# Conv block: reordered tensor-engine stages (hidden layer, output projection, attention products, query product), with matching moves on the vector and scalar engines

A Trainium2 kernel in raw Bass, reviewed for correctness before it was run.

## The reference

~~~python
import numpy as np
import jax
import jax.numpy as jnp
def _softmax(x, axis=-1):
    return jax.nn.softmax(x, axis=axis)
def _gelu(x):
    return jax.nn.gelu(x, approximate=True)
def _silu(x):
    return jax.nn.silu(x)
def _sigmoid(x):
    return jax.nn.sigmoid(x)
def _layernorm(x, axis=-1, eps=1e-05):
    m = jnp.mean(x, axis=axis, keepdims=True)
    v = jnp.var(x, axis=axis, keepdims=True)
    return (x - m) / jnp.sqrt(v + eps)
def _scatter_add(tgt, idx, src, axis=0):
    return tgt.at[idx].add(src)
def _segment_sum(src, seg, n):
    return jax.ops.segment_sum(src, seg, n)
kernel_name = 'mk_conv_attn_hybrid_d2_conv_nchw384_r4_2e5aeb'
def setup_inputs(seed: int=0):
    np.random.seed(seed)
    _w = jnp.asarray
    def _rec_inputs():
        import jax
        import jax.numpy as jnp
        _gk = jax.random.key(seed)
        x = -0.0004039 + 1 * jax.random.normal(jax.random.fold_in(_gk, 1), (32, 96, 32, 32), jnp.float32)
        return x
    x = _rec_inputs()
    def _L0_conv_setup():
        import math
        import jax, jax.numpy as jnp
        import numpy as np
        C = 96
        NH = 8
        HD = C // NH
        HIDDEN = int(C * 4.0)
        EPS = 1e-05
        key = jax.random.key(seed)
        ks = jax.random.split(key, 8)
        s = 0.02
        return {'x': jax.random.normal(ks[0], (32, C, 32, 32), dtype=jnp.float32), 'qkv_w': jax.random.normal(ks[1], (C, 3 * C), dtype=jnp.float32) * s, 'proj_w': jax.random.normal(ks[2], (C, C), dtype=jnp.float32) * s, 'proj_b': jnp.zeros((C,), dtype=jnp.float32), 'ln_g': jnp.ones((C,), dtype=jnp.float32), 'ln_b': jnp.zeros((C,), dtype=jnp.float32), 'fc1_w': jax.random.normal(ks[3], (C, HIDDEN), dtype=jnp.float32) * s, 'fc1_b': jnp.zeros((HIDDEN,), dtype=jnp.float32), 'fc2_w': jax.random.normal(ks[4], (HIDDEN, C), dtype=jnp.float32) * s, 'fc2_b': jnp.zeros((C,), dtype=jnp.float32)}
    _L0_conv_all = _L0_conv_setup()
    _L0_conv_in = {k: v for k, v in _L0_conv_all.items() if k in ('qkv_w', 'proj_w', 'proj_b', 'ln_g', 'ln_b', 'fc1_w', 'fc1_b', 'fc2_w', 'fc2_b')}
    del _L0_conv_all
    def _L1_attn_setup():
        import jax, jax.numpy as jnp
        import numpy as np
        N_HEADS = 6
        key = jax.random.key(seed)
        ks = jax.random.split(key, 5)
        B, T, C = (32, 64, 96)
        s = 0.02
        return {'x': jax.random.normal(ks[0], (B, T, C), jnp.float32), 'Wk': jax.random.normal(ks[1], (C, C), jnp.float32) * s, 'Wq': jax.random.normal(ks[2], (C, C), jnp.float32) * s, 'Wv': jax.random.normal(ks[3], (C, C), jnp.float32) * s, 'Wp': jax.random.normal(ks[4], (C, C), jnp.float32) * s, 'bp': jnp.zeros((C,), jnp.float32)}
    _L1_attn_all = _L1_attn_setup()
    _L1_attn_in = {k: v for k, v in _L1_attn_all.items() if k in ('Wk', 'Wq', 'Wv', 'Wp', 'bp')}
    del _L1_attn_all
    def _L1_ffn_setup():
        import jax, jax.numpy as jnp
        import numpy as np
        NUM_GROUPS = 5
        EPS = 1e-05
        QB = 128.0
        def _binarize_weights_groupwise(W):
            n_out = W.shape[0]
            gs = n_out // NUM_GROUPS
            Wb = jnp.zeros_like(W)
            for g in range(NUM_GROUPS):
                wg = W[g * gs:(g + 1) * gs]
                z = wg - wg.mean()
                ste = z + jax.lax.stop_gradient(jnp.sign(z) - z)
                Wb = Wb.at[g * gs:(g + 1) * gs].set(ste)
            return Wb
        def _quantize_activations_groupwise(x):
            n = x.shape[0]
            gs = n // NUM_GROUPS
            xq = jnp.zeros_like(x)
            for g in range(NUM_GROUPS):
                ag = x[g * gs:(g + 1) * gs]
                gamma = jnp.max(jnp.abs(ag))
                xq = xq.at[g * gs:(g + 1) * gs].set(jnp.clip(ag * QB / (gamma + EPS), -QB + EPS, QB - EPS))
            return xq
        def _bitlinear(x, W, b):
            Wb = _binarize_weights_groupwise(W)
            y = jnp.einsum('btc,oc->bto', x, Wb) + b
            return _quantize_activations_groupwise(y)
        key = jax.random.key(seed)
        k1, k2, k3, k4, k5 = jax.random.split(key, 5)
        B, T, C = (10, 512, 96)
        H = 4 * C
        lim1 = 1.0 / np.sqrt(C)
        lim2 = 1.0 / np.sqrt(H)
        x = jax.random.normal(k1, (B, T, C), dtype=jnp.float32)
        W1 = jax.random.uniform(k2, (H, C), minval=-lim1, maxval=lim1, dtype=jnp.float32)
        b1 = jax.random.uniform(k3, (H,), minval=-lim1, maxval=lim1, dtype=jnp.float32)
        W2 = jax.random.uniform(k4, (C, H), minval=-lim2, maxval=lim2, dtype=jnp.float32)
        b2 = jax.random.uniform(k5, (C,), minval=-lim2, maxval=lim2, dtype=jnp.float32)
        return {'x': x, 'W1': W1, 'b1': b1, 'W2': W2, 'b2': b2}
    _L1_ffn_all = _L1_ffn_setup()
    _L1_ffn_in = {k: v for k, v in _L1_ffn_all.items() if k in ('W1', 'b1', 'W2', 'b2')}
    del _L1_ffn_all
    return {'x': x, 'L0_conv_qkv_w': _L0_conv_in['qkv_w'], 'L0_conv_proj_w': _L0_conv_in['proj_w'], 'L0_conv_proj_b': _L0_conv_in['proj_b'], 'L0_conv_ln_g': _L0_conv_in['ln_g'], 'L0_conv_ln_b': _L0_conv_in['ln_b'], 'L0_conv_fc1_w': _L0_conv_in['fc1_w'], 'L0_conv_fc1_b': _L0_conv_in['fc1_b'], 'L0_conv_fc2_w': _L0_conv_in['fc2_w'], 'L0_conv_fc2_b': _L0_conv_in['fc2_b'], 'L1_attn_Wk': _L1_attn_in['Wk'], 'L1_attn_Wq': _L1_attn_in['Wq'], 'L1_attn_Wv': _L1_attn_in['Wv'], 'L1_attn_Wp': _L1_attn_in['Wp'], 'L1_attn_bp': _L1_attn_in['bp'], 'L1_ffn_W1': _L1_ffn_in['W1'], 'L1_ffn_b1': _L1_ffn_in['b1'], 'L1_ffn_W2': _L1_ffn_in['W2'], 'L1_ffn_b2': _L1_ffn_in['b2']}
def reference(x, L0_conv_qkv_w, L0_conv_proj_w, L0_conv_proj_b, L0_conv_ln_g, L0_conv_ln_b, L0_conv_fc1_w, L0_conv_fc1_b, L0_conv_fc2_w, L0_conv_fc2_b, L1_attn_Wk, L1_attn_Wq, L1_attn_Wv, L1_attn_Wp, L1_attn_bp, L1_ffn_W1, L1_ffn_b1, L1_ffn_W2, L1_ffn_b2):
    import jax
    import jax.numpy as jnp
    def _L0_conv_ref(x, qkv_w, proj_w, proj_b, ln_g, ln_b, fc1_w, fc1_b, fc2_w, fc2_b):
        import math
        import jax, jax.numpy as jnp
        import numpy as np
        C = 96
        NH = 8
        HD = C // NH
        HIDDEN = int(C * 4.0)
        EPS = 1e-05
        B, Cc, H, W = x.shape
        L = H * W
        xs = jnp.transpose(x, (0, 2, 3, 1)).reshape(B, L, Cc)
        mu = jnp.mean(xs, axis=-1, keepdims=True)
        var = jnp.mean((xs - mu) ** 2, axis=-1, keepdims=True)
        xn = (xs - mu) / jnp.sqrt(var + EPS) * ln_g + ln_b
        mid = jax.nn.silu(xn @ fc1_w + fc1_b) @ fc2_w + fc2_b
        mid = mid.reshape(B, L, NH, HD).transpose(0, 2, 1, 3)
        qkv = (xs @ qkv_w).reshape(B, L, 3, NH, HD).transpose(2, 0, 3, 1, 4)
        q, k, v = (qkv[0], qkv[1], qkv[2])
        q = q / jnp.linalg.norm(q, axis=-1, keepdims=True)
        k = k / jnp.linalg.norm(k, axis=-1, keepdims=True)
        attn = jnp.einsum('bhld,bhle->bhde', k, v)
        o = 0.5 * v + 1.0 / math.pi * jnp.einsum('bhld,bhde->bhle', q, attn)
        o = o / jnp.linalg.norm(o, axis=-1, keepdims=True)
        o = o + mid
        o = o.transpose(0, 2, 1, 3).reshape(B, L, Cc)
        o = o @ proj_w + proj_b
        return jnp.transpose(o, (0, 2, 1)).reshape(B, Cc, H, W)
    def _L1_attn_ref(x, Wk, Wq, Wv, Wp, bp):
        import jax, jax.numpy as jnp
        import numpy as np
        N_HEADS = 6
        B, T, C = x.shape
        H = N_HEADS
        hs = C // H
        k = (x @ Wk).reshape(B, H, T, hs)
        q = (x @ Wq).reshape(B, H, T, hs)
        v = (x @ Wv).reshape(B, H, T, hs)
        scale = C ** (-0.5)
        wei = jnp.einsum('bhtd,bhsd->bhts', q, k) * scale
        mask = jnp.tril(jnp.ones((T, T), dtype=bool))
        wei = jnp.where(mask, wei, -jnp.inf)
        wei = jax.nn.softmax(wei, axis=-1)
        out = jnp.einsum('bhts,bhsd->bhtd', wei, v).reshape(B, T, C)
        return out @ Wp + bp
    def _L1_ffn_ref(x, W1, b1, W2, b2):
        import jax, jax.numpy as jnp
        import numpy as np
        NUM_GROUPS = 5
        EPS = 1e-05
        QB = 128.0
        def _binarize_weights_groupwise(W):
            n_out = W.shape[0]
            gs = n_out // NUM_GROUPS
            Wb = jnp.zeros_like(W)
            for g in range(NUM_GROUPS):
                wg = W[g * gs:(g + 1) * gs]
                z = wg - wg.mean()
                ste = z + jax.lax.stop_gradient(jnp.sign(z) - z)
                Wb = Wb.at[g * gs:(g + 1) * gs].set(ste)
            return Wb
        def _quantize_activations_groupwise(x):
            n = x.shape[0]
            gs = n // NUM_GROUPS
            xq = jnp.zeros_like(x)
            for g in range(NUM_GROUPS):
                ag = x[g * gs:(g + 1) * gs]
                gamma = jnp.max(jnp.abs(ag))
                xq = xq.at[g * gs:(g + 1) * gs].set(jnp.clip(ag * QB / (gamma + EPS), -QB + EPS, QB - EPS))
            return xq
        def _bitlinear(x, W, b):
            Wb = _binarize_weights_groupwise(W)
            y = jnp.einsum('btc,oc->bto', x, Wb) + b
            return _quantize_activations_groupwise(y)
        h = _bitlinear(x, W1, b1)
        h = jax.nn.gelu(h, approximate=False)
        out = _bitlinear(h, W2, b2)
        return out
    def _gn(v, G=32, eps=1e-05):
        B_, C_, H_, W_ = v.shape
        g = v.reshape(B_, G, C_ // G, H_, W_)
        m = jnp.mean(g, axis=(2, 3, 4), keepdims=True)
        s = jnp.var(g, axis=(2, 3, 4), keepdims=True)
        return ((g - m) / jnp.sqrt(s + eps)).reshape(v.shape)
    def _ln_c(v, eps=1e-06):
        m = jnp.mean(v, axis=1, keepdims=True)
        s = jnp.var(v, axis=1, keepdims=True)
        return (v - m) / jnp.sqrt(s + eps)
    def _ln_t(v, eps=1e-05):
        m = jnp.mean(v, axis=-1, keepdims=True)
        s = jnp.var(v, axis=-1, keepdims=True)
        return (v - m) / jnp.sqrt(s + eps)
    def _to_tokens(v):
        B_, C_, H_, W_ = v.shape
        return v.reshape(B_, C_, H_ * W_).transpose(0, 2, 1)
    def _from_tokens(t, like):
        B_, C_, H_, W_ = like.shape
        return t.transpose(0, 2, 1).reshape(B_, C_, H_, W_)
    x = x + _L0_conv_ref(_gn(x), L0_conv_qkv_w, L0_conv_proj_w, L0_conv_proj_b, L0_conv_ln_g, L0_conv_ln_b, L0_conv_fc1_w, L0_conv_fc1_b, L0_conv_fc2_w, L0_conv_fc2_b)
    t = _to_tokens(x)
    t = t + _L1_attn_ref(_ln_t(t), L1_attn_Wk, L1_attn_Wq, L1_attn_Wv, L1_attn_Wp, L1_attn_bp)
    t = t + _L1_ffn_ref(_ln_t(t), L1_ffn_W1, L1_ffn_b1, L1_ffn_W2, L1_ffn_b2)
    x = _from_tokens(t, x)
    return x
_drawn_inputs = setup_inputs
def setup_inputs(seed=0):
    import zlib
    import numpy as np
    out = dict(_drawn_inputs(seed))
    spreads = {'L0_conv_proj_b': (0.0, 0.1),
     'L0_conv_ln_g': (1.0, 0.6),
     'L0_conv_ln_b': (0.0, 0.8),
     'L0_conv_fc1_b': (0.0, 0.8),
     'L0_conv_fc2_b': (0.0, 0.395),
     'L1_attn_bp': (0.0, 0.1)}
    factors = {'L0_conv_fc1_w': 6.614,
     'L0_conv_fc2_w': 5.674,
     'L1_attn_Wk': 8.0,
     'L1_attn_Wq': 8.0,
     'L1_attn_Wv': 8.0,
     'L1_attn_Wp': 8.0,
     'L1_ffn_b1': 8.0,
     'L1_ffn_b2': 8.0}
    for name, (base, spread) in spreads.items():
        noise = np.random.default_rng([zlib.crc32(name.encode()), seed]).standard_normal(out[name].shape)
        drawn = base * np.exp(spread * noise) if base else spread * noise
        out[name] = jnp.asarray(drawn.astype(out[name].dtype))
    for name, factor in factors.items():
        out[name] = (out[name] * factor).astype(out[name].dtype)
    return out
~~~

## The kernel before

This version passed the check below.

Parts that the change does not touch are left out, as marked.

~~~python
import concourse.bass as bass
from concourse import mybir
from contextlib import ExitStack
import math
FP32 = mybir.dt.float32
BF16 = mybir.dt.bfloat16
U32 = mybir.dt.uint32
ALU = mybir.AluOpType
ACT = mybir.ActivationFunctionType
AX = mybir.AxisListType
BATCH, C, SIDE = 32, 96, 32
L = SIDE * SIDE
P = 128
TILES = L // P
BANK = 512
HIDDEN = 4 * C
CHUNKS = HIDDEN // P
GN_CH = C // 32
LIN_HEADS, LIN_DIM = 8, C // 8
HEADS, HD = 6, C // 6
ROWS = L * C // HD
NHEADS = BATCH * HEADS
PW = 3 * HD // 2
PACK = PW + HD + PW
STACK = 6 * HD
GROUPS = 5
GB = BATCH // GROUPS
QB, QEPS = 128.0, 1e-5
NEG = -1.0e30
def _bcast(ap, axis, n):
# ... lines 31 to 33 left out
    return ap.broadcast_to(shape)
def _above(sem_wait, sem, value):
    if not isinstance(value, int) or value > 0:
        sem_wait(sem, value)
def _constants(nc, ctx):
    def sb(name, shape, dt=FP32):
        return ctx.enter_context(nc.sbuf_tensor(name, shape, dt))
# ... lines 41 to 63 left out
def prepare(nc, w, A):
    ctx = ExitStack()
    with ctx:
        def sb(name, shape, dt=FP32):
            return ctx.enter_context(nc.sbuf_tensor(name, shape, dt))
        def sem(name):
            return ctx.enter_context(nc.semaphore(name))
# ... lines 71 to 96 left out
        bank = [ctx.enter_context(nc.psum_tensor(f"prep{i}", [P, BANK], FP32)) for i in range(8)]
# ... lines 98 to 120 left out
        NLOADS = len(loads)
        MADE = 16
        with nc.Block() as block:
# ... lines 124 to 209 left out
            def _(pe):
# ... lines 211 to 229 left out
                pe.matmul(bank[1][0:C, 0:GROUPS], ones1[:, 0:C], s1[:, :], start=True, stop=True)
                pe.matmul(bank[2][:, 0:GROUPS], ones2[:, :], sp2[:, :], start=True, stop=True).then_inc(products, 1)
def _pipeline(eng, body, items, stages, unroll):
    first = -(-(stages + 2) // unroll) * unroll
# ... lines 234 to 242 left out
    for i in range(last, items + stages - 1):
        peeled(i)
def _dmas(lap, slot, back, slots):
    return (lap + ((slot - back) // slots + 1)) * 16
def conv_block(nc, w, x_in, x1, rows):
    with ExitStack() as ctx:
        def sb(name, shape, dt=FP32):
            return ctx.enter_context(nc.sbuf_tensor("cb_" + name, shape, dt))
        def sem(name):
            return ctx.enter_context(nc.semaphore("cb_" + name))
        X = sb("x", [C, 2, L])
        XR = sb("x_again", [C, 2, L])
        X1 = sb("x1", [C, 2, L])
        XS = sb("xs", [C, 2, L])
        STATS = sb("stats", [C, 2, 6])
        MV = sb("mean_var", [C, 4])
        GS = sb("group_stats", [C, 4])
        GV = sb("group_var", [C, 3])
        QKV = sb("qkv", [P, 2, TILES, 4 * C])
        SQ = sb("squares", [P, TILES, 3 * C])
        NS = sb("norm_sums", [P, TILES, 16])
        NR = sb("norm_roots", [P, 2, TILES, 16])
        VS = sb("var_sums", [P, TILES])
        VR = sb("var_roots", [P, TILES])
        KR = sb("k_scale", [P, TILES, 8])
        XRS = sb("x_scale", [P, TILES])
        KH = sb("k_hat", [P, 2, TILES, C])
        XN = sb("xn", [P, 2, TILES, C])
        QV = sb("q_norm_v", [P, 2, TILES, C])
        O = sb("o", [P, TILES, C])
        OSQ = sb("o_squares", [P, TILES, C])
        OS = sb("o_sums", [P, TILES * 8])
        OR = sb("o_roots", [P, TILES * 8])
        OI = sb("o_scale", [P, TILES * 8])
        OH = sb("o_hat", [P, TILES, C])
        AM = sb("attn_matrix", [C, C])
        MM = sb("query_matrix", [C, C])
        XNT = sb("xn_t", [C, L])
        OHT = sb("o_hat_t", [C, L])
        HT = sb("hidden_t", [P, 2, CHUNKS, L])
        AQKV = sb("a_qkv", [P, 2, TILES, 3 * C])
        ASQ = sb("a_squares", [P, TILES, C])
        AVS = sb("a_var_sums", [P, TILES])
        AVR = sb("a_var_roots", [P, TILES])
        ASC = sb("a_scale", [P, 2, TILES])
        AQK = sb("a_qk", [P, TILES * HEADS, 2, HD])
        AR1 = sb("a_rest", [P, TILES * HEADS, 2, HD])
        PK = sb("packed", [P, 2, TILES * HEADS, PACK], U32)
        def part(slot, n):
            return PK[:, slot, :, :].bitcast(BF16).rearrange("p r (m d) -> p r m d", d=HD)[:, :, n:n + 6:5, :]
        pq, pt, pf, po = (ctx.enter_context(nc.psum_tensor("cb_ps_" + n, [P, 2 * BANK], FP32))
                          for n in ("qkv", "turn", "hidden", "out"))
        KV, M_, G_ = po[0:C, 0:C], po[0:C, C:2 * C], po[0:C, 2 * C:2 * C + 3]
# ... lines 296 to 304 left out
        S = {n: sem(n) for n in names}
        def halves(ps):
            return ps[:, :].rearrange("p (a n) -> p a n", a=2)[:, :, 0:4 * C]
        with nc.Block() as block:
            @block.sync
            def _(sp):
                def body(i, r, lap, on):
                    if on(0):
                        _above(sp.wait_ge, S["xs_ready"], i - 1)
                        sp.dma_start(X[:, r, :], x_in[i]).then_inc(x_loaded[r], 16)
                    if on(3):
                        _above(sp.wait_ge, S["x1_ready"], i - 4)
                        sp.dma_start(XR[:, (r + 1) % 2, :], x_in[i - 3]).then_inc(xr_loaded[(r + 1) % 2], 16)
                    if on(4):
                        sp.wait_ge(S["x1_ready"], i - 3)
                        sp.dma_start(x1[i - 4], X1[:, r, :]).then_inc(x1_stored[r], 16)
                    if on(7):
                        sp.wait_ge(S["low_ready"], i - 6)
# ... lines 323 to 326 left out
                for r in range(2):
                    sp.wait_ge(x1_stored[r], 16 * (BATCH // 2))
                    sp.wait_ge(rows_stored[r], 16 * (BATCH // 2))
            @block.vector
            def _(dve):
                def body(i, r, lap, on):
                    q = (r + 1) % 2
                    if on(5):
                        dve.wait_ge(S["a_copied"], TILES * (i - 4))
                        dve.tensor_reduce(AVS[:, :], ASQ[:, :, :], AX.X, ALU.add).then_inc(S["a_sums"], 1)
                    if on(0):
                        dve.wait_ge(x_loaded[r], _dmas(lap, r, 0, 2))
                        for a in range(2):
                            dve.bn_stats(STATS[:, a, :], X[:, r, a * BANK:(a + 1) * BANK]).then_inc(S["bn_parts"], 1)
                        dve.wait_ge(S["bn_parts"], 2 * i + 2)
                        _above(dve.wait_ge, S["g_done"], i)
                    if on(2):
                        dve.wait_ge(S["kv_done"], i - 1)
                        dve.tensor_tensor(AM[:, :], KV, w["head_blocks"][:, :], ALU.mult).then_inc(S["a_ready"], 1)
                    if on(0):
                        dve.bn_aggr(MV[:, 0:2], STATS[:, :, :]).then_inc(S["bn_done"], 1)
                        dve.wait_ge(S["bn_done"], i + 1)
                        dve.scalar_tensor_tensor(out=MV[:, 2:3], in0=MV[:, 0:1], scalar=MV[:, 0:1], in1=MV[:, 1:2],
                                                 op0=ALU.mult, op1=ALU.add).then_inc(S["mv_ready"], 1)
                    if on(3):
                        dve.wait_ge(S["o_squares"], i - 2)
                        dve.tensor_reduce(OS[:, :], OSQ[:, :, :].rearrange("p t (h d) -> p (t h) d", d=LIN_DIM),
                                          AX.X, ALU.add).then_inc(S["o_sums"], 1)
                        dve.wait_ge(S["o_roots"], i - 2)
                        _above(dve.wait_ge, S["ohat_ready"], i - 3)
                        dve.reciprocal(OI[:, :], OR[:, :]).then_inc(S["o_scale"], 1)
                    if on(0):
# ... lines 359 to 363 left out
                    if on(2):
                        dve.wait_ge(S["m_done"], i - 1)
                        dve.tensor_copy(MM[:, :], M_).then_inc(S["m_ready"], 1)
                    if on(5):
                        dve.wait_ge(S["a_roots"], i - 4)
                        _above(dve.wait_ge, S["v_ready"], i - 6)
                        dve.reciprocal(ASC[:, q, :], AVR[:, :]).then_inc(S["a_scale"], 1)
                        dve.wait_ge(S["a_scale"], i - 4)
                        _above(dve.wait_ge, S["rest_ready"], i - 5)
                        dve.tensor_tensor(AQK[:, :, :, :].rearrange("p (t j) s d -> p t (j s d)", j=HEADS),
                                          AQKV[:, q, :, 0:2 * C], _bcast(ASC[:, q, :], 2, 2 * C),
# ... lines 375 to 379 left out
                    if on(1):
                        dve.wait_ge(S["squares"], 2 * i)
                        dve.tensor_reduce(VS[:, :], SQ[:, :, 2 * C:3 * C], AX.X, ALU.add)
                        dve.tensor_reduce(NS[:, :, :],
                                          SQ[:, :, 0:2 * C].rearrange("p t (h d) -> p t h d", d=LIN_DIM),
                                          AX.X, ALU.add).then_inc(S["norm_sums"], 1)
                        dve.wait_ge(S["norm_roots"], 2 * i)
                        dve.reciprocal(XRS[:, :], VR[:, :]).then_inc(S["norm_scales"], 1)
                        dve.reciprocal(KR[:, :, :], NR[:, q, :, 8:16]).then_inc(S["norm_scales"], 1)
                        dve.wait_ge(S["norm_scales"], 2 * i)
                        dve.tensor_tensor(XN[:, q, :, :], QKV[:, q, :, 3 * C:4 * C], _bcast(XRS[:, :], 2, C),
                                          ALU.mult).then_inc(S["xn_ready"], 1)
                        dve.tensor_tensor(KH[:, q, :, :].rearrange("p t (h d) -> p t h d", d=LIN_DIM),
                                          QKV[:, q, :, C:2 * C].rearrange("p t (h d) -> p t h d", d=LIN_DIM),
                                          _bcast(KR[:, :, :], 3, LIN_DIM), ALU.mult).then_inc(S["khat_ready"], 1)
                    if on(2):
                        dve.wait_ge(S["u_done"], i - 1)
                        dve.wait_ge(S["qv_ready"], i - 1)
                        _above(dve.wait_ge, S["ohat_ready"], i - 2)
                        dve.scalar_tensor_tensor(out=O[:, :, :].rearrange("p (a t) c -> p a (t c)", a=2),
                                                 in0=QV[:, r, :, :].rearrange("p (a t) c -> p a (t c)", a=2),
                                                 scalar=0.5, in1=halves(pf), op0=ALU.mult,
                                                 op1=ALU.add).then_inc(S["o_ready"], 1)
                    if on(0):
                        dve.wait_ge(S["gn_std"], i + 1)
                        dve.reciprocal(GV[:, 2:3], GV[:, 1:2]).then_inc(S["gn_scale"], 1)
                        dve.wait_ge(S["gn_scale"], i + 1)
                        _above(dve.wait_ge, S["u_done"], i - 1)
                        dve.tensor_scalar(XS[:, r, :], X[:, r, :], GS[:, 0:1], GV[:, 2:3], ALU.subtract,
                                          ALU.mult).then_inc(S["xs_ready"], 1)
                    if on(3):
                        dve.wait_ge(S["out_done"], i - 2)
                        dve.wait_ge(xr_loaded[q], _dmas(lap, r, 3, 2))
                        _above(dve.wait_ge, x1_stored[q], _dmas(lap, r, 5, 2))
                        _above(dve.wait_ge, S["a_psum"], TILES * (i - 4))
                        dve.scalar_tensor_tensor(out=X1[:, q, :], in0=po[0:C, :], scalar=w["out_bias"][:, 0:1],
                                                 in1=XR[:, q, :], op0=ALU.add, op1=ALU.add).then_inc(S["x1_ready"], 1)
                _pipeline(dve, body, BATCH, 7, 2)
            @block.gpsimd
            def _(pool):
                def body(i, r, lap, on):
                    q = (r + 1) % 2
                    if on(3):
                        pool.wait_ge(S["o_scale"], i - 2)
                        _above(pool.wait_ge, S["oht_psum"], i - 3)
                        pool.tensor_tensor(OH[:, :, :].rearrange("p t (h d) -> p (t h) d", d=LIN_DIM),
                                           O[:, :, :].rearrange("p t (h d) -> p (t h) d", d=LIN_DIM),
                                           _bcast(OI[:, :], 2, LIN_DIM), ALU.mult).then_inc(S["ohat_ready"], 1)
                    if on(5):
                        pool.wait_ge(S["a_scale"], i - 4)
                        _above(pool.wait_ge, rows_stored[q], _dmas(lap, r, 7, 2))
                        v = PK[:, q, :, PW:PW + HD].bitcast(FP32).rearrange("p (t j) d -> p t j d", j=HEADS)
                        pool.tensor_tensor(v, AQKV[:, q, :, 2 * C:3 * C].rearrange("p t (j d) -> p t j d", d=HD),
                                           _bcast(_bcast(ASC[:, q, :], 2, HEADS), 3, HD),
                                           ALU.mult).then_inc(S["v_ready"], 1)
                        pool.wait_ge(S["high_ready"], i - 4)
                        _above(pool.wait_ge, S["low_ready"], i - 5)
                        pool.tensor_tensor(AR1[:, :, :, :], AQK[:, :, :, :], part(q, 0),
                                           ALU.subtract).then_inc(S["rest_ready"], 1)
# ... lines 439 to 445 left out
            def _(act):
                def body(i, r, lap, on):
# ... lines 448 to 451 left out
                    if on(2):
                        act.wait_ge(S["xnt_psum"], i - 1)
                        act.activation(XNT[:, :], pt[0:C, :], ACT.Copy).then_inc(S["xnt_ready"], 1)
                    if on(6):
                        act.wait_ge(S["rest_ready"], i - 5)
                        act.activation(part(r, 1), AR1[:, :, :, :], ACT.Copy).then_inc(S["mid_ready"], 1)
                    if on(5):
                        act.wait_ge(S["a_sums"], i - 4)
                        act.activation(AVR[:, :], AVS[:, :], ACT.Sqrt, bias=w["eps"][:, 0:1],
                                       scale=1.0 / C).then_inc(S["a_roots"], 1)
                    if on(3):
                        act.wait_ge(S["o_sums"], i - 2)
                        act.activation(OR[:, :], OS[:, :], ACT.Sqrt).then_inc(S["o_roots"], 1)
                    if on(1):
                        for t in range(TILES):
                            act.wait_ge(S["qkv_psum"], 8 * (i - 1) + t + 1)
                            act.activation(QKV[:, q, t, :], pq[:, (t % 2) * BANK:(t % 2) * BANK + 4 * C],
                                           ACT.Copy).then_inc(S["qkv_copied"], 1)
                        act.wait_ge(S["qkv_copied"], 8 * i)
                        act.activation(SQ[:, :, 2 * C:3 * C], QKV[:, q, :, 3 * C:4 * C],
                                       ACT.Square).then_inc(S["squares"], 1)
                        act.activation(SQ[:, :, 0:2 * C], QKV[:, q, :, 0:2 * C], ACT.Square).then_inc(S["squares"], 1)
                    if on(5):
                        act.wait_ge(S["qk_ready"], i - 4)
                        _above(act.wait_ge, rows_stored[q], _dmas(lap, r, 7, 2))
                        act.activation(part(q, 0), AQK[:, :, :, :], ACT.Copy).then_inc(S["high_ready"], 1)
                    if on(3):
                        act.wait_ge(S["oht_psum"], i - 2)
                        act.activation(OHT[:, :], pt[0:C, :], ACT.Copy).then_inc(S["oht_ready"], 1)
                    if on(0):
                        act.wait_ge(S["gn_var"], i + 1)
                        act.activation(GV[:, 1:2], GV[:, 0:1], ACT.Sqrt, bias=w["eps"][0:C, 0:1],
                                       scale=-1.0).then_inc(S["gn_std"], 1)
                    if on(1):
                        act.wait_ge(S["norm_sums"], i)
                        act.activation(VR[:, :], VS[:, :], ACT.Sqrt, bias=w["eps"][:, 0:1],
                                       scale=1.0 / C).then_inc(S["norm_roots"], 1)
                        act.activation(NR[:, q, :, :], NS[:, :, :], ACT.Sqrt).then_inc(S["norm_roots"], 1)
                    if on(2):
                        for k in range(CHUNKS):
                            for a in range(2):
                                act.wait_ge(S["fc1_psum"], 6 * (i - 2) + 2 * k + a + 1)
                                act.activation(HT[:, r, k, a * BANK:(a + 1) * BANK], pf[:, a * BANK:(a + 1) * BANK],
                                               ACT.Silu, bias=w["fc1_bias"][:, k:k + 1]).then_inc(S["hid_ready"], 1)
                    if on(4):
                        for t in range(TILES):
                            act.wait_ge(S["a_psum"], TILES * (i - 4) + t + 1)
                            if t == 0:
                                _above(act.wait_ge, S["v_ready"], i - 5)
                                _above(act.wait_ge, S["a_sums"], i - 4)
                            act.activation(AQKV[:, r, t, :], pq[:, (t % 2) * BANK:(t % 2) * BANK + 3 * C], ACT.Copy)
                            act.activation(ASQ[:, t, :], pq[:, (t % 2) * BANK + 3 * C:(t % 2) * BANK + 4 * C],
                                           ACT.Square).then_inc(S["a_copied"], 1)
                _pipeline(act, body, BATCH, 7, 2)
            @block.tensor
            def _(pe):
                def body(i, r, lap, on):
                    q = (r + 1) % 2
                    if on(2):
                        pe.wait_ge(S["xn_ready"], i - 1)
                        _above(pe.wait_ge, S["oht_ready"], i - 3)
                        for t in range(TILES):
                            mm = pe.transpose(pt[0:C, t * P:(t + 1) * P], XN[:, r, t, :], w["ident"][:, :])
                        mm.then_inc(S["xnt_psum"], 1)
                        pe.wait_ge(S["khat_ready"], i - 1)
                    if on(4):
                        pe.wait_ge(S["x1_ready"], i - 3)
                    if on(2):
                        for t in range(TILES):
# ... lines 521 to 524 left out
                    if on(0):
                        pe.wait_ge(S["mv_ready"], i + 1)
                        pe.matmul(G_, w["group_mean"][:, :], MV[:, 0:3], start=True, stop=True).then_inc(S["g_done"], 1)
                    if on(1):
                        pe.wait_ge(S["xs_ready"], i)
                        for t in range(TILES):
# ... lines 531 to 536 left out
                            pe.matmul(pq[:, (t % 2) * BANK:(t % 2) * BANK + 4 * C], XS[:, q, t * P:(t + 1) * P],
                                      w["w_lin"][:, :], start=True, stop=True).then_inc(S["qkv_psum"], 1)
                    if on(0):
                        pe.wait_ge(S["g_copied"], i + 1)
                    if on(2):
                        pe.matmul(M_, w["wq_t"][:, :], AM[:, :], start=True, stop=True).then_inc(S["m_done"], 1)
                    if on(3):
                        pe.wait_ge(S["ohat_ready"], i - 2)
                        if on(2):
                            pe.wait_ge(S["xnt_ready"], i - 1)
                        for t in range(TILES):
                            mm = pe.transpose(pt[0:C, t * P:(t + 1) * P], OH[:, t, :], w["ident"][:, :])
                        mm.then_inc(S["oht_psum"], 1)
                    if on(2):
                        pe.wait_ge(S["xnt_ready"], i - 1)
                        _above(pe.wait_ge, S["o_ready"], i - 2)
                        for k in range(CHUNKS):
                            for a in range(2):
                                if k:
                                    pe.wait_ge(S["hid_ready"], 6 * (i - 2) + 2 * k + a - 1)
                                pe.matmul(pf[:, a * BANK:(a + 1) * BANK], w["fc1"][:, k * P:(k + 1) * P],
                                          XNT[:, a * BANK:(a + 1) * BANK], start=True,
                                          stop=True).then_inc(S["fc1_psum"], 1)
                        pe.wait_ge(S["m_ready"], i - 1)
                        pe.wait_ge(S["hid_ready"], 6 * (i - 1))
                        for t in range(TILES):
                            c0 = (t // 4) * BANK + (t % 4) * C
                            mm = pe.matmul(pf[:, c0:c0 + C], XS[:, r, t * P:(t + 1) * P], MM[:, :], start=True,
                                           stop=True)
                        mm.then_inc(S["u_done"], 1)
                    if on(4):
                        for t in range(TILES):
                            if t >= 2:
                                pe.wait_ge(S["a_copied"], 8 * (i - 4) + t - 1)
                            elif on(1):
                                pe.wait_ge(S["qkv_copied"], 8 * (i - 1) + t + 7)
                            elif on(5):
                                pe.wait_ge(S["a_copied"], 8 * (i - 5) + t + 7)
                            pe.matmul(pq[:, (t % 2) * BANK:(t % 2) * BANK + 4 * C], X1[:, r, t * P:(t + 1) * P],
                                      w["w_attn"][:, :], start=True, stop=True).then_inc(S["a_psum"], 1)
                    if on(3):
                        pe.wait_ge(S["oht_ready"], i - 2)
                        for a in range(2):
                            half = slice(a * BANK, (a + 1) * BANK)
                            for k in range(CHUNKS):
                                pe.matmul(po[0:C, half], w["fc2"][:, k, :], HT[:, q, k, half], start=(k == 0),
                                          stop=False)
                            mm = pe.matmul(po[0:C, half], w["proj"][:, :], OHT[:, half], start=False, stop=True)
                        mm.then_inc(S["out_done"], 1)
                _pipeline(pe, body, BATCH, 7, 2)
def _score_units():
    units = [[(0, 0, BANK, 0)], [(0, BANK, BANK, 0)]]
    for kb in range(1, TILES // 2 + 1):
        q0 = kb * P
        units.append([(kb, q0, BANK, 0)])
        rest = L - q0 - BANK
        if rest:
            other = TILES - kb
            units.append([(kb, q0 + BANK, rest, 0), (other, other * P, kb * P, rest)])
    return units
def causal_attention(nc, w, rows, att):
    scale = C ** -0.5
    UNITS = _score_units()
    NU = len(UNITS)
    QUNITS = [(qb, k0, min(BANK, (qb + 1) * P - k0)) for qb in range(TILES)
              for k0 in range(0, (qb + 1) * P, BANK)]
    NQ = len(QUNITS)
    SLOTS = 4
    RING = 3
    QBANKS, KBANKS = 3, 2
    LAG = 2
    VW = 32
    QG = P // VW
    with ExitStack() as ctx:
        def sb(name, shape, dt=FP32):
            return ctx.enter_context(nc.sbuf_tensor("at_" + name, shape, dt))
        def pb(name, shape, dt=FP32):
            return ctx.enter_context(nc.psum_tensor("at_ps_" + name, shape, dt))
        def sem(name):
            return ctx.enter_context(nc.semaphore("at_" + name))
        ST = sb("stacks", [P, SLOTS, TILES, PW + PACK + PW], U32)
        V = sb("v", [P, SLOTS, TILES, VW])
        QT = sb("q_t", [P, SLOTS, L], BF16)
        KT = sb("k_t", [P, SLOTS, L], BF16)
        MX = sb("unit_max", [P, TILES, 2])
        NM = sb("neg_max", [P, TILES])
        MP = sb("max_parts", [P, TILES, 32], BF16)
        PR = sb("probs", [P, RING, BANK])
        RC = sb("recip", [P, TILES])
        ONE = sb("one", [P, 1, 1])
        OT = sb("out_t", [P, 2 * P])
        AT = sb("att", [P, SLOTS, TILES, HD])
# ... lines 629 to 639 left out
        S = {n: sem(n) for n in names}
# ... lines 641 to 646 left out
        with nc.Block() as block:
            @block.sync
            def _(sp):
                def body(i, r, lap, on):
                    if on(0):
                        _above(sp.wait_ge, S["k_turned"], i - SLOTS + 1)
                        _above(sp.wait_ge, S["spread"], i - SLOTS + 1)
                        sp.dma_start(ST[:, r, :, PW:PW + PACK], src[i]).then_inc(loaded[r], 16)
                    if on(5):
# ... lines 656 to 662 left out
            def _(pool):
# ... lines 664 to 667 left out
                pool.wait_ge(S["one_set"], 1)
                def body(i, r, lap, on):
                    if on(0):
                        pool.wait_ge(loaded[r], _dmas(lap, r, 0, SLOTS))
                        _above(pool.wait_ge, S["values"], NU * (i - SLOTS + 1))
                        v = ST[:, r, :, 2 * PW:2 * PW + HD].bitcast(FP32)
                        pool.tensor_tensor(V[:, r, :, 0:HD], v, ONE[:, :, :].broadcast_to([P, TILES, HD]), ALU.mult)
# ... lines 675 to 683 left out
            def _(pe):
                pe.wait_ge(S["set_up"], 2)
                def turn_q(i, r):
                    pe.wait_ge(S["spread"], i + 1)
                    _above(pe.wait_ge, S["max_ready"], i - 1)
                    for t in range(TILES):
                        mm = pe.transpose(turned[0:STACK, t * P:(t + 1) * P], q_stack(r)[:, t, :], w["ident_bf"][:, :])
# ... lines 691 to 703 left out
                def turn_out(h):
                    pe.wait_ge(S["out_copied"], h + 1)
                    _above(pe.wait_ge, S["out_ready"], h)
                    for a in range(2):
                        mm = pe.transpose(po[:, a * P:(a + 1) * P], OT[:, a * P:(a + 1) * P], w["ident"][:, :])
                    mm.then_inc(S["out_turned"], 1)
                def query_scores(h, slot, u):
                    qb, k0, n = QUNITS[u]
                    if u == 0:
                        pe.wait_ge(S["q_ready"], h + 1)
                        pe.wait_ge(S["k_ready"], h + 1)
                    _above(pe.wait_ge, S["unit_max"], NQ * h + u - QBANKS + 1)
                    diag = k0 + n == (qb + 1) * P
                    mm = pe.matmul(pq[:, u % QBANKS, 0:n], QT[0:STACK, slot, qb * P:(qb + 1) * P],
# ... lines 718 to 722 left out
                def key_scores(h, slot, u):
                    if u == 0:
                        pe.wait_ge(S["max_ready"], h + 1)
                    _above(pe.wait_ge, S["probs"], NU * h + u - KBANKS + 1)
                    for kb, q0, n, c0 in UNITS[u]:
                        diag = q0 == kb * P
# ... lines 729 to 734 left out
                def values(h, slot, u):
                    pe.wait_ge(S["probs"], NU * h + u + 1)
                    if u == 0:
                        _above(pe.wait_ge, S["out_copied"], h)
                    for kb, q0, n, c0 in UNITS[u]:
                        for b in range(n // P):
# ... lines 741 to 745 left out
                    mm.then_inc(S["values"], 1)
                def body(i, r, lap, on):
                    nq = 0
                    for u in range(NU):
# ... lines 750 to 770 left out
            def _(act):
                def body(i, r, lap, on):
                    q = (r - 1) % SLOTS
                    for u in range(NU):
                        back = 3 if u >= LAG else 4
                        if on(back):
                            v = (u - LAG) % NU
                            act.wait_ge(S["k_scores"], NU * (i - back) + v + 1)
                            _above(act.wait_ge, S["values"], NU * (i - back) + v - RING + 1)
                            act.activation(PR[:, v % RING, :], pk[:, ((r - back) % SLOTS * NU + v) % KBANKS, :], ACT.Exp,
                                           scale=scale).then_inc(S["probs"], 1)
                        if u == 3 and on(1):
                            act.wait_ge(S["q_turned"], i)
                            act.activation(QT[0:STACK, q, :], turned[0:STACK, :], ACT.Copy).then_inc(S["q_ready"], 1)
                        if u == 6 and on(1):
                            act.wait_ge(S["k_turned"], i)
                            act.activation(KT[0:STACK, q, :], turned[0:STACK, :], ACT.Copy).then_inc(S["k_ready"], 1)
                _pipeline(act, body, NHEADS, 5, SLOTS)
            @block.vector
            def _(dve):
# ... lines 791 to 796 left out
                dve.wait_ge(S["parts_set"], 1)
                def body(i, r, lap, on):
                    for u, (qb, k0, n) in enumerate(QUNITS):
                        if on(2):
# ... lines 801 to 810 left out
                        if u == 9 and on(4):
                            dve.wait_ge(S["out_turned"], i - 3)
                            dve.reciprocal(RC[:, :], out_ps[:, :, HD]).then_inc(S["recip"], 1)
                            dve.wait_ge(S["recip"], i - 3)
                            _above(dve.wait_ge, stored[r], _dmas(lap, r, 8, SLOTS))
                            dve.tensor_tensor(AT[:, r, :, :], out_ps[:, :, 0:HD], _bcast(RC[:, :], 2, HD),
                                              ALU.mult).then_inc(S["out_ready"], 1)
                    if on(2):
                        dve.wait_ge(S["unit_max"], NQ * (i - 1))
                        dve.tensor_reduce(NM[:, :], MX[:, :, :], AX.X, ALU.max, negate=True).then_inc(S["head_max"], 1)
                        dve.wait_ge(S["head_max"], i - 1)
                        _above(dve.wait_ge, S["max_turned"], i - 2)
                        dve.tensor_copy(MP[:, :, 0], NM[:, :]).then_inc(S["max_high"], 1)
                        dve.wait_ge(S["max_high"], i - 1)
# ... lines 825 to 827 left out
def project_and_ffn(nc, w, att, x1, y_out):
    LIMIT = QB - QEPS
    REST = BATCH - GROUPS * GB
    with ExitStack() as ctx:
        def sb(name, shape, dt=FP32):
            return ctx.enter_context(nc.sbuf_tensor("ff_" + name, shape, dt))
        def sem(name):
            return ctx.enter_context(nc.semaphore("ff_" + name))
        AR = sb("att_rows", [P, 2, TILES, C])
        X1 = sb("x1", [C, 2, L])
        AT = sb("att_t", [C, L])
        X2 = sb("x2", [C, GB, L])
        SQ = sb("squares", [P, TILES, C])
        VS = sb("var_sums", [P, TILES])
        VR = sb("var_roots", [P, TILES])
        SCALE = sb("scale", [P, TILES])
        XN = sb("xn", [P, 2, TILES, C])
        XNT = sb("xn_t", [C + 1, L])
        Y1 = sb("hidden", [P, GB, CHUNKS, L])
        Y2 = sb("ffn", [C, GB, L])
        OUT = sb("out", [C, 2, L])
        G1, G2 = sb("max1", [P, GB]), sb("max2", [C, GB])
        ROW = sb("row_of_ones", [1, P])
        M1, M2 = sb("group_max1", [P, 4]), sb("group_max2", [C, 4])
        pt, py, pc, pf = (ctx.enter_context(nc.psum_tensor("ff_ps_" + n, [P, 2 * BANK], FP32))
# ... lines 853 to 860 left out
        S = {n: sem(n) for n in names}
# ... lines 862 to 865 left out
        with nc.Block() as block:
            @block.sync
            def _(sp):
                def load(j, entry):
                    sp.dma_start(AR[:, j % 2, :, :], att[entry].rearrange("(t p) c -> p t c", p=P)
                                 ).then_inc(a_loaded[j % 2], 16)
                    sp.dma_start(X1[:, j % 2, :], x1[entry]).then_inc(x_loaded[j % 2], 16)
                load(0, 0)
                load(1, 1)
# ... lines 875 to 892 left out
            def _(pe):
                pe.wait_ge(S["ones_set"], 2)
                def body(g, n, size):
                    full = size == GB
                    def hidden(j, k):
                        for a in range(2):
                            if k or j:
# ... lines 900 to 961 left out
            def _(act):
                def body(g, n, size):
                    full = size == GB
                    for j in range(size + 2):
                        if full and j >= 2:
                            act.wait_ge(S["xn_turned"], n(j - 1))
                            act.activation(XNT[0:C, :], pt[0:C, :], ACT.Copy).then_inc(S["xnt_ready"], 1)
                        if j < size:
                            act.wait_ge(S["att_turned"], n(j + 1))
                            act.activation(AT[:, :], pt[0:C, :], ACT.Copy).then_inc(S["att_copied"], 1)
                        if full and 1 <= j <= size:
                            act.wait_ge(S["xc_done"], n(j))
# ... lines 974 to 998 left out
            def _(dve):
                dve.memset(ROW[:, :], 1.0).then_inc(S["ones_set"], 1)
                dve.memset(XNT[C:C + 1, :], 1.0).then_inc(S["ones_set"], 1)
                def group_scale(g, entry, peak, maxima, M, name, all_name, scale_name):
                    dve.wait_ge(S[peak], entry)
# ... lines 1004 to 1011 left out
                def body(g, n, size):
                    full = size == GB
                    def peak1(j):
                        dve.wait_ge(S["y1_copied"], 6 * n(j + 1))
                        dve.tensor_reduce(G1[:, j:j + 1], Y1[:, j, :, :], AX.XY, ALU.max,
                                          apply_absolute_value=True).then_inc(S["y1_max"], 1)
                    for j in range(size + 2):
                        if full and 1 <= j <= size:
                            q = (j - 1) % 2
                            dve.wait_ge(S["squares"], n(j))
                            dve.tensor_reduce(VS[:, :], SQ[:, :, :], AX.X, ALU.add).then_inc(S["var_sums"], 1)
                            dve.wait_ge(S["var_roots"], n(j))
                            dve.reciprocal(SCALE[:, :], VR[:, :]).then_inc(S["scale"], 1)
# ... lines 1025 to 1041 left out
                    for j in range(size + 1):
# ... lines 1043 to 1047 left out
                        if j:
                            dve.wait_ge(S["y2_ready"], n(j))
                            dve.tensor_reduce(G2[:, j - 1:j], Y2[:, j - 1, :], AX.X, ALU.max,
                                              apply_absolute_value=True).then_inc(S["y2_max"], 1)
                    group_scale(g, n(size), "y2_max", G2, M2, "max2", "all_max2", "scale2")
                    dve.wait_ge(S["scale2"], 2 * g + 2)
# ... lines 1054 to 1063 left out
def build(nc, A, out):
    x1 = nc.dram_tensor("x_after_conv", [BATCH, C, L], FP32, kind="Internal").ap()
    rows = nc.dram_tensor("qkv_rows", [BATCH, L, HEADS * PACK], U32, kind="Internal").ap()
    att = nc.dram_tensor("attention_rows", [BATCH, L, C], FP32, kind="Internal").ap()
# ... lines 1068 to 1075 left out
_INS = ['x', 'L0_conv_qkv_w', 'L0_conv_proj_w', 'L0_conv_proj_b', 'L0_conv_ln_g', 'L0_conv_ln_b',
        'L0_conv_fc1_w', 'L0_conv_fc1_b', 'L0_conv_fc2_w', 'L0_conv_fc2_b', 'L1_attn_Wk', 'L1_attn_Wq',
        'L1_attn_Wv', 'L1_attn_Wp', 'L1_attn_bp', 'L1_ffn_W1', 'L1_ffn_b1', 'L1_ffn_W2', 'L1_ffn_b2']
def kernel(**inputs):
# ... lines 1080 to 1085 left out
    for name in _INS:
        a = _np.ascontiguousarray(inputs[name])
        arrays[f"in_{name}_dram"] = a
        args[name] = nc.dram_tensor(f"in_{name}_dram", a.shape, _mybir.dt.from_np(a.dtype), kind="ExternalInput").ap()
    out = nc.dram_tensor("out_0_dram", (BATCH, C, SIDE, SIDE), _mybir.dt.from_np(_np.dtype("float32")),
# ... lines 1091 to 1095 left out
~~~

## The change

The change shortens the critical path of one pipeline trip in `conv_block`. The fc1 products are split into a `hidden(i, k)` helper, so the tensor engine can run fc2 and the projection of the older image while the scalar engine applies Silu to the first hidden chunk. The attention products then fill the wait before the query product. The vector engine forms `X1` earlier, and the scalar engine copies `OHT` earlier, so that both follow the new order.

~~~diff
--- before.py
+++ after.py
@@ -391,8 +391,15 @@
                                           ALU.mult).then_inc(S["xn_ready"], 1)
                         dve.tensor_tensor(KH[:, q, :, :].rearrange("p t (h d) -> p t h d", d=LIN_DIM),
                                           QKV[:, q, :, C:2 * C].rearrange("p t (h d) -> p t h d", d=LIN_DIM),
                                           _bcast(KR[:, :, :], 3, LIN_DIM), ALU.mult).then_inc(S["khat_ready"], 1)
+                    if on(3):
+                        dve.wait_ge(S["out_done"], i - 2)
+                        dve.wait_ge(xr_loaded[q], _dmas(lap, r, 3, 2))
+                        _above(dve.wait_ge, x1_stored[q], _dmas(lap, r, 5, 2))
+                        _above(dve.wait_ge, S["a_psum"], TILES * (i - 4))
+                        dve.scalar_tensor_tensor(out=X1[:, q, :], in0=po[0:C, :], scalar=w["out_bias"][:, 0:1],
+                                                 in1=XR[:, q, :], op0=ALU.add, op1=ALU.add).then_inc(S["x1_ready"], 1)
                     if on(2):
                         dve.wait_ge(S["u_done"], i - 1)
                         dve.wait_ge(S["qv_ready"], i - 1)
                         _above(dve.wait_ge, S["ohat_ready"], i - 2)
@@ -406,15 +413,8 @@
                         dve.wait_ge(S["gn_scale"], i + 1)
                         _above(dve.wait_ge, S["u_done"], i - 1)
                         dve.tensor_scalar(XS[:, r, :], X[:, r, :], GS[:, 0:1], GV[:, 2:3], ALU.subtract,
                                           ALU.mult).then_inc(S["xs_ready"], 1)
-                    if on(3):
-                        dve.wait_ge(S["out_done"], i - 2)
-                        dve.wait_ge(xr_loaded[q], _dmas(lap, r, 3, 2))
-                        _above(dve.wait_ge, x1_stored[q], _dmas(lap, r, 5, 2))
-                        _above(dve.wait_ge, S["a_psum"], TILES * (i - 4))
-                        dve.scalar_tensor_tensor(out=X1[:, q, :], in0=po[0:C, :], scalar=w["out_bias"][:, 0:1],
-                                                 in1=XR[:, q, :], op0=ALU.add, op1=ALU.add).then_inc(S["x1_ready"], 1)
                 _pipeline(dve, body, BATCH, 7, 2)
             @block.gpsimd
             def _(pool):
                 def body(i, r, lap, on):
@@ -470,15 +470,15 @@
                         act.wait_ge(S["qkv_copied"], 8 * i)
                         act.activation(SQ[:, :, 2 * C:3 * C], QKV[:, q, :, 3 * C:4 * C],
                                        ACT.Square).then_inc(S["squares"], 1)
                         act.activation(SQ[:, :, 0:2 * C], QKV[:, q, :, 0:2 * C], ACT.Square).then_inc(S["squares"], 1)
+                    if on(3):
+                        act.wait_ge(S["oht_psum"], i - 2)
+                        act.activation(OHT[:, :], pt[0:C, :], ACT.Copy).then_inc(S["oht_ready"], 1)
                     if on(5):
                         act.wait_ge(S["qk_ready"], i - 4)
                         _above(act.wait_ge, rows_stored[q], _dmas(lap, r, 7, 2))
                         act.activation(part(q, 0), AQK[:, :, :, :], ACT.Copy).then_inc(S["high_ready"], 1)
-                    if on(3):
-                        act.wait_ge(S["oht_psum"], i - 2)
-                        act.activation(OHT[:, :], pt[0:C, :], ACT.Copy).then_inc(S["oht_ready"], 1)
                     if on(0):
                         act.wait_ge(S["gn_var"], i + 1)
                         act.activation(GV[:, 1:2], GV[:, 0:1], ACT.Sqrt, bias=w["eps"][0:C, 0:1],
                                        scale=-1.0).then_inc(S["gn_std"], 1)
@@ -504,8 +504,14 @@
                                            ACT.Square).then_inc(S["a_copied"], 1)
                 _pipeline(act, body, BATCH, 7, 2)
             @block.tensor
             def _(pe):
+                def hidden(i, k):
+                    for a in range(2):
+                        if k:
+                            pe.wait_ge(S["hid_ready"], 6 * (i - 2) + 2 * k + a - 1)
+                        pe.matmul(pf[:, a * BANK:(a + 1) * BANK], w["fc1"][:, k * P:(k + 1) * P],
+                                  XNT[:, a * BANK:(a + 1) * BANK], start=True, stop=True).then_inc(S["fc1_psum"], 1)
                 def body(i, r, lap, on):
                     q = (r + 1) % 2
                     if on(2):
                         pe.wait_ge(S["xn_ready"], i - 1)
@@ -549,22 +555,22 @@
                         mm.then_inc(S["oht_psum"], 1)
                     if on(2):
                         pe.wait_ge(S["xnt_ready"], i - 1)
                         _above(pe.wait_ge, S["o_ready"], i - 2)
-                        for k in range(CHUNKS):
-                            for a in range(2):
-                                if k:
-                                    pe.wait_ge(S["hid_ready"], 6 * (i - 2) + 2 * k + a - 1)
-                                pe.matmul(pf[:, a * BANK:(a + 1) * BANK], w["fc1"][:, k * P:(k + 1) * P],
-                                          XNT[:, a * BANK:(a + 1) * BANK], start=True,
-                                          stop=True).then_inc(S["fc1_psum"], 1)
-                        pe.wait_ge(S["m_ready"], i - 1)
-                        pe.wait_ge(S["hid_ready"], 6 * (i - 1))
-                        for t in range(TILES):
-                            c0 = (t // 4) * BANK + (t % 4) * C
-                            mm = pe.matmul(pf[:, c0:c0 + C], XS[:, r, t * P:(t + 1) * P], MM[:, :], start=True,
-                                           stop=True)
-                        mm.then_inc(S["u_done"], 1)
+                        hidden(i, 0)
+                    if on(3):
+                        for a in range(2):
+                            half = slice(a * BANK, (a + 1) * BANK)
+                            for k in range(CHUNKS):
+                                pe.matmul(po[0:C, half], w["fc2"][:, k, :], HT[:, q, k, half], start=(k == 0),
+                                          stop=False)
+                            if a == 0:
+                                pe.wait_ge(S["oht_ready"], i - 2)
+                            mm = pe.matmul(po[0:C, half], w["proj"][:, :], OHT[:, half], start=False, stop=True)
+                        mm.then_inc(S["out_done"], 1)
+                    if on(2):
+                        hidden(i, 1)
+                        hidden(i, 2)
                     if on(4):
                         for t in range(TILES):
                             if t >= 2:
                                 pe.wait_ge(S["a_copied"], 8 * (i - 4) + t - 1)
@@ -573,17 +579,16 @@
                             elif on(5):
                                 pe.wait_ge(S["a_copied"], 8 * (i - 5) + t + 7)
                             pe.matmul(pq[:, (t % 2) * BANK:(t % 2) * BANK + 4 * C], X1[:, r, t * P:(t + 1) * P],
                                       w["w_attn"][:, :], start=True, stop=True).then_inc(S["a_psum"], 1)
-                    if on(3):
-                        pe.wait_ge(S["oht_ready"], i - 2)
-                        for a in range(2):
-                            half = slice(a * BANK, (a + 1) * BANK)
-                            for k in range(CHUNKS):
-                                pe.matmul(po[0:C, half], w["fc2"][:, k, :], HT[:, q, k, half], start=(k == 0),
-                                          stop=False)
-                            mm = pe.matmul(po[0:C, half], w["proj"][:, :], OHT[:, half], start=False, stop=True)
-                        mm.then_inc(S["out_done"], 1)
+                    if on(2):
+                        pe.wait_ge(S["m_ready"], i - 1)
+                        pe.wait_ge(S["hid_ready"], 6 * (i - 1))
+                        for t in range(TILES):
+                            c0 = (t // 4) * BANK + (t % 4) * C
+                            mm = pe.matmul(pf[:, c0:c0 + C], XS[:, r, t * P:(t + 1) * P], MM[:, :], start=True,
+                                           stop=True)
+                        mm.then_inc(S["u_done"], 1)
                 _pipeline(pe, body, BATCH, 7, 2)
 def _score_units():
     units = [[(0, 0, BANK, 0)], [(0, BANK, BANK, 0)]]
     for kb in range(1, TILES // 2 + 1):
~~~

## The check

The check is the build for the chip, then a run in the instruction-level simulator with its race detector on. The run must end, and the outputs must be finite and agree with the reference within bounds. The ways it can end:

A. it passes
B. a data race: two accesses to the same memory (SBUF, PSUM or DRAM) that nothing orders, a PSUM bank conflict among them
C. a semaphore race: a wait that different increments can meet, or an increment or clear that is not ordered with a wait and can change what the wait sees
D. deadlock or hang: instructions wait on each other for ever, whether the build finds the cycle, the simulator stops, or the run times out
E. NaN or inf turns up in an output or on the way
F. wrong values: finite, but they differ from the reference by more than the check allows
G. a read of memory that was never written or still holds another tile's data, or an access out of bounds
H. the build refuses the kernel: no space, an operand or instruction that the hardware rules do not allow, or a check of the builder such as low-precision accumulation
I. the chip stops the program with an error

## The review, before the run

Stages are numbered by `on(s)`. At trip i, stage s handles image i-s, and `q` is the other slot.

**`po` bank 0 (least trusted).** `KV, M_, G_ = po[0:C, 0:C], po[0:C, C:2 * C], po[0:C, 2 * C:2 * C + 3]` all lie in the first bank of `po`. fc2 writes `po[0:C, half]`, and for a=0 that is columns 0..511, so it covers `M_` at columns 96..191.

`M_` is written by PE (`m_done`) and read by DVE in `dve.tensor_copy(MM[:, :], M_).then_inc(S["m_ready"], 1)`.

- In the old order PE ran `pe.wait_ge(S["m_ready"], i - 1)` before the query product. fc2 came after that, so the same wait also protected `M_` from fc2.
- In the new order that wait stands with the query product at the end of the trip, and fc2 comes right after `hidden(i, 0)`.

Take trip 3, the first with both `on(2)` and `on(3)`. PE issues the `M_` matmul for image 1, which raises `m_done` to 2. It then meets these waits before the first fc2 matmul:

- `ohat_ready` >= 1. Pool raises it after `o_scale`, which DVE issues before its `M_` copy.
- `xnt_ready` >= 2. ACT raises it after PE's first transposes of the trip.
- `o_ready` >= 1. DVE raised it in trip 2.

`hidden(i, 0)` waits on nothing, because its wait is under `if k:`. None of these signals comes after the trip-3 copy of `M_`.

`oht_ready` is waited on only after three fc2 matmuls. Its producer on ACT follows PE's transposes and the QKV copies, so it does not follow the copy either.

The DVE read of `M_` and the first fc2 write with `start=(k == 0)` are therefore unordered. They touch the same bytes in the same bank and quadrants. The page "PSUM — Partial Sum Buffer" of the Trainium skill asks for PE writes and VectorE reads to be kept apart by bank and quadrant.

In practice the Pool multiply for `OH` probably gives the copy time to finish, so values may well come out right. No semaphore guarantees it, and it recurs on every trip where both stages run.

**Other uses of `po`.** `G_` is safe while `on(0)` holds, because PE waits for `g_copied` before the `M_` matmul. DVE's read of the finished output is closed by `x1_ready` >= i-3 before the next trip's KV.

**`HT`.** fc2 reads `HT[:, q]`, written by ACT in trip i-1. PE waited for `hid_ready` 6(i-2) at the end of that trip. ACT refills the slot in trip i+1 only after `fc1_psum` from a `hidden` call later in PE order. Safe.

**`pf`.** `hidden(i, 0)` follows `o_ready` i-2. For k=1, a=0 the wait is 6(i-2)+1, which is the Silu read of bank 0. The query product waits for all six. Safe.

**`pt`, `OHT`, `XNT`.** `oht_ready` i-3 guards the first transposes and `xnt_ready` guards the second. ACT overwrites each SBUF copy only after transposes that PE issues after its last use. Safe.

**`X1`.** The moved DVE write keeps its four waits. `a_psum` 8(i-4) is reached in trip i-1, and the store count is unchanged. Safe.

**`XS`, `MM`, `pq`.** `XS` is overwritten only after `u_done` i-1. `MM` is overwritten after the next `m_done`, which PE issues after the query product. `pq` waits are unchanged. Safe.

**Deadlock.** DVE's earlier `out_done` wait needs fc2 and `oht_ready`; both need only Pool's `OH` and earlier signals. `u_done` now follows the attention products. Their `a_copied` needs ACT after all six Silu copies, and `hidden(i, 1)` and `hidden(i, 2)` come before them. No cycle found.

**Counts, shapes, numerics.** Each trip still makes six `fc1_psum`, one `out_done`, one `u_done` and eight `a_psum` increments. Operands, accumulation flags and dtypes are unchanged.

Chances: A 9%, B 84%, C 1%, D 2%, E 0.5%, F 2%, G 0.5%, H 0.5%, I 0.5%.

Forecast: B.

## The result

The version failed with a data race.

~~~text
PsumBankConflict: PSUM bank conflict (core 0): DVE READ(cb_ps_out) and the earlier PE WRITE(cb_ps_out) both use PSUM bank 6, partitions 0-31, and nothing orders them: the earlier instruction is PE instruction #110 and engine DVE is only synchronized with PE instructions through #97. Two engines may not access one 2048-byte PSUM bank within the same 32-partition quadrant at the same time, reads included and whether or not their bytes overlap (here partitions 0-95 on PE and 0-95 on DVE): the bank is one single-ported RAM per partition and the hardware does not arbitrate. On trn2 the NEFF runs to completion and NRT reports TRAINIUM_NC_ERROR_TYPE_PSUM_COLLISION (NRT_EXEC_COMPLETED_WITH_ERR, code 1004), a colliding read can return corrupted data and a colliding Activation or DVE write is mostly dropped; measured for every pairing of a PE write, an Activation read or write and a DVE read or write in one block, clean across quadrants and across banks. Order the two with a semaphore wait, or put them on different banks. (neuron-cc's scheduler fences such pairs, in a pass concourse does not run; Tile serializes the accesses to each PSUM bank.)
Prior Instruction I-2479 :  PE Matmult out=[dt.float32@cb_ps_out_set:[[1024, 96], [1, 512]]] in=[dt.float32@cb_hidden_t_set+2048:[[6144, 128], [1, 512]], dt.float32@fc2_set+192:[[288, 128], [1, 96]]] start_tensor_calc=False stop_tensor_calc=False tile_size=(128, 128) tile_position=(0, 0) 
Current Instruction I-519 : DVE TensorCopy wait:S[cb_m_done]>=2 out=[dt.float32@cb_query_matrix_set:[[96, 96], [1, 96]]] in=[dt.float32@cb_ps_out_set+96:[[1024, 96], [1, 96]]]  update:S[cb_m_ready]++1
~~~

## The repair

A later version passed the same check. Against the failing version:

~~~diff
--- before.py
+++ after.py
@@ -552,18 +552,20 @@
                             pe.wait_ge(S["xnt_ready"], i - 1)
                         for t in range(TILES):
                             mm = pe.transpose(pt[0:C, t * P:(t + 1) * P], OH[:, t, :], w["ident"][:, :])
                         mm.then_inc(S["oht_psum"], 1)
                     if on(2):
                         pe.wait_ge(S["xnt_ready"], i - 1)
                         _above(pe.wait_ge, S["o_ready"], i - 2)
                         hidden(i, 0)
                     if on(3):
+                        if on(2):
+                            pe.wait_ge(S["m_ready"], i - 1)
                         for a in range(2):
                             half = slice(a * BANK, (a + 1) * BANK)
                             for k in range(CHUNKS):
                                 pe.matmul(po[0:C, half], w["fc2"][:, k, :], HT[:, q, k, half], start=(k == 0),
                                           stop=False)
                             if a == 0:
                                 pe.wait_ge(S["oht_ready"], i - 2)
                             mm = pe.matmul(po[0:C, half], w["proj"][:, :], OHT[:, half], start=False, stop=True)
                         mm.then_inc(S["out_done"], 1)
~~~

## Why

**The fault.** `M_` is a slice of the first bank of `po`: `KV, M_, G_ = po[0:C, 0:C], po[0:C, C:2 * C], po[0:C, 2 * C:2 * C + 3]`. The fc2 products for a=0 write `po[0:C, half]`, which is columns 0 to 511 of that bank. They therefore overwrite `M_` in columns 96 to 191.

DVE reads `M_` in `dve.tensor_copy(MM[:, :], M_).then_inc(S["m_ready"], 1)`. Before the change, PE met `pe.wait_ge(S["m_ready"], i - 1)` ahead of the query product, and fc2 came later in the same trip. That wait protected `MM` for the query product, and it also held fc2 back until `M_` had been read. The change moved fc2 up and moved the wait, with the query product, to the end of the trip. The second protection was lost.

**The message, counted out.** The copy waits for `S[cb_m_done]>=2`. The code has `dve.wait_ge(S["m_done"], i - 1)`, so i = 3, the first trip with both `on(2)` and `on(3)`. DVE is synchronized with PE through #97. If #97 is the `M_` matmul, which raises `m_done`, the PE operations after it are:

- eight transposes of `OH`, #98 to #105;
- two matmuls of `hidden(i, 0)`, #106 and #107;
- fc2 for a=0 with k = 0, 1, 2, #108 to #110.

The operands of the PE instruction agree. `cb_hidden_t_set+2048` is slot 0, chunk 2, first half, and `fc2_set+192` is chunk 2, at 96 columns per chunk. So #110 is the third fc2 matmul, and #108 with `start=True` had already been issued.

Before #108, PE waits for `ohat_ready`, `xnt_ready` and `o_ready`. In the DVE's order the `o_scale` that releases Pool's `OH` comes before the `M_` copy, and `o_ready` 1 dates from the trip before. `xnt_ready` comes from ACT after PE's own transposes. None of them implies that the copy has run.

**The repair.** It adds `pe.wait_ge(S["m_ready"], i - 1)` under `if on(2):`, ahead of the fc2 loop. `m_ready` is attached to the copy itself, and the threshold i-1 counts this trip's copy. So every fc2 write to the bank now follows the read. This cures the race, since fc2 writes the bank only after the copy has read `M_`, and the later version passed.

The `on(2)` guard is right. In the last trips, where `on(2)` is false, no new `M_` is made, and the last one was awaited with the query product of its own trip. The later `m_ready` wait stays. It is the only `m_ready` wait in trip 2, where `on(3)` is false, and adds nothing once the new wait has run. The wait closes no cycle that can be seen here: in DVE order the `M_` copy stands before the moved `X1` step, which waits for `out_done`.

**Not involved.** The repair leaves the DVE move of `X1`, the ACT move of `OHT`, the `hidden` helper and the late query product as they were, and the check passed with them. The late `oht_ready` wait also stays.

**Not settled.** The message calls the PE write the earlier access, but it does not show whether the simulated `MM` took wrong values. The cost of the added wait is not shown.

## On a chip

It could do harm on a chip: "PSUM — Partial Sum Buffer" in the Trainium skill says that TensorE and VectorE meeting on one bank and quadrant raise `PSUM_COLLISION` and that a colliding read mostly returns wrong data. Even without a same-cycle collision, the code lets fc2 with `start=True` replace `M_` before it is copied, which would feed wrong numbers into `MM`. How often the timing would bring this about on a chip is not shown.

## The review in hindsight

The review named the fault and its letter. The deciding step was to place `M_` by columns inside the bank that fc2 writes, and then to ask what the old position of `pe.wait_ge(S["m_ready"], i - 1)` had protected besides the query product. It then listed the waits between the `M_` matmul and the first fc2 matmul in trip 3 and showed that none follows the copy. The message shows that trip and that pair of accesses, with the third fc2 matmul as the one reported.

One remark is weaker than the rest: "In practice the Pool multiply for `OH` probably gives the copy time to finish". No durations were worked out for it, and the message lists the PE write as the earlier of the two accesses. The forecast did not rest on that remark.

## What to carry to other kernels

When a block of matmuls is moved ahead of a wait, list everything that the wait protected in the old order, including buffers that its name does not mention. Here a wait that named `MM` also kept a whole-bank accumulation off a small product in the same PSUM bank. For PSUM slices, write down which bank each one lies in, and check every access to that bank against every access by another engine, reads against reads included, whether or not the columns overlap.
